# Macaron block: quantized SiLU feed-forward, causal linear attention, feed-forward again

A Trainium2 kernel in raw Bass, and a series of changes to it. Each change is traced through the code, then its result is given.

The kernel runs a feed-forward half, an attention layer and a second feed-forward half over N = B * L / 128 tiles of 128 rows held in `x_sb`. Each layer is a software pipeline: in step `i` every engine's step function works on tiles at fixed distances from `i`, and buffers built as pairs are indexed with `par` and `oth`. PE multiplies into PSUM, VectorE and ScalarE read PSUM and do most of the elementwise work, GPSIMD does further elementwise parts, and DMAs load, transpose and store. Order between instructions comes from semaphores: `ready` waits for the count t + 1, and `freed` waits for t - bufs + 1, both plus `base` in the feed-forward halves, so that a buffer is reused only after its last reader. The Trainium skill's page "PSUM — Partial Sum Buffer" states that the VectorE, ScalarE and GPSIMD queues are strict FIFO, that matmuls complete in program order and that an increment attached to an engine instruction fires when it completes, so a wait on one instruction also covers what that engine issued earlier.

## The inputs

The reference program's inputs, by name, type and shape:

~~~text
L0_attn_x: float32 [16, 1024, 256]
L0_attn_Wqkv: float32 [768, 256]
L0_attn_bqkv: float32 [768]
L0_attn_Wout: float32 [256, 256]
L0_attn_bout: float32 [256]
L0_attn_gamma: float32 [256]
L0_attn_beta: float32 [256]
L0_ffn_w_gate: float32 [704, 256]
L0_ffn_w_up: float32 [704, 256]
L0_ffn_w_down: float32 [256, 704]
~~~

## The kernel

This version passes the check below. Parts that the changes do not touch are left out, as marked.

~~~python
from contextlib import ExitStack
from dataclasses import dataclass
from typing import Callable
import math
import concourse.bass as bass
from concourse import mybir
F32 = mybir.dt.float32
F16 = mybir.dt.float16
BF16 = mybir.dt.bfloat16
I16 = mybir.dt.int16
I32 = mybir.dt.int32
ALU = mybir.AluOpType
ACT = mybir.ActivationFunctionType
AXX = mybir.AxisListType.X
RMAX = bass.bass_isa.ReduceOp.max
P = 128
D = 256
DC = D // P
INNER = 704
SUB = P // 2
BLK = 16
XB = D // BLK
HB = INNER // BLK
HEADS, E = 16, 16
LN_EPS = 1e-5
FEAT_EPS = 1e-4
MIN_SCALE = 1e-12
EXP_MASK = 0x7F800000
HALF_MIN = 2.0 ** -14
TO_CODE = 1.5 * 2.0 ** 32
RPOW2_BITS = float((2 * 127 + 14) << 23)
WS = 2.0 ** 13
HL = 2 * INNER
HLC = HL // P
HIC = -(-INNER // P)
GU_SLICES = [(0, 512), (512, 1024), (1024, 2 * INNER)]
def blocks(ap):
    return ap.rearrange("p (b k) -> p b k", k=BLK)
def over_block(ap, n):
    return ap.unsqueeze(2).to_broadcast([ap.shape[0], n, BLK])
def column(ap, t):
    return ap[:, bass.ds(t, 1)]
def valid(t, n):
    return not isinstance(t, int) or 0 <= t < n
TURN = 8
ATTN_TURN = 4
def in_order(eng, step, first, end):
    for i in range(first, end):
        step(eng, i, i % 2)
def in_turns(eng, step, first, end, turn):
    with eng.Fori(first, end - turn + 1, turn) as i:
        for k in range(turn):
            step(eng, i + k, (first + k) % 2)
FIRST, DEPTH = 12, 6
def stages(eng, N, ffn_0, attn, ffn_1, ffn_ahead=6):
    first, ahead = FIRST, 4
    def loop_end(n_ahead, begin, turn):
        return begin + (N - n_ahead - begin) // turn * turn
# ... lines 59 to 72 left out
def macaron(nc, x, wqkv, bqkv, wout, bout, gamma, beta, wg, wu, wd, out):
    B, L, _ = x.shape
    N = B * L // P
    CH = L // P
    x_t = x.rearrange("b (c p) d -> (b c) p d", p=P)
    out_t = out.rearrange("b (c p) d -> (b c) p d", p=P)
    with ExitStack() as whole:
        def sem(name):
            return whole.enter_context(nc.semaphore(name))
        def sbuf(name, shape, dt=F32, scope=whole):
            return scope.enter_context(nc.sbuf_tensor(name, shape, dt))
# ... lines 84 to 95 left out
        A = attention_constants(sbuf, N)
        area = (nc.sbuf_base + 31) // 32 * 32
        sbuf("stage_area", [P, (nc.sbuf_usable_end - nc.sbuf_base) // 4 - 16])
        def at(name, offset, shape, dt=F32):
            return nc.alloc_sbuf_tensor_at(name, shape, dt, offset=area + offset)
# ... lines 101 to 265 left out
def prepare_ffn(nc, sem, scratch, wg, wu, wd, wgu_hi, wgu_lo, wd_hi, wd_lo, unscale, ident, ident16, minus_half, eps, minus_one, offsets):
    COLS = DC * INNER
    NB = COLS // BLK
    RT = INNER // SUB
    GATE_UP, DOWN = (0, 1), 2
    PREPARED = 9
    with ExitStack() as scope:
# ... lines 273 to 292 left out
        first_tile = scope.enter_context(nc.psum_tensor("ps_first_tile", [P, 3, 512]))
        ps = scope.enter_context(nc.psum_tensor("ps_prep", [P, 5, 1024], F16))
# ... lines 295 to 303 left out
        def load_gate_up(sp):
            for w, src in zip(GATE_UP, (wg, wu)):
                for kc in range(DC):
                    sp.dma_start(raw[w][kc * SUB:(kc + 1) * SUB].rearrange("p (t k) -> p t k", t=RT),
                                 src[:, kc * P:(kc + 1) * P].rearrange("(t p) k -> p t k", p=SUB)).then_inc(loaded[w], 16)
        def load_down(sp):
            sp.dma_start(raw[DOWN].rearrange("p (t k) -> p t k", t=DC), wd.rearrange("(t p) k -> p t k", p=P)).then_inc(loaded[DOWN], 16)
# ... lines 311 to 328 left out
        def mark(ins):
            nonlocal n_step
            n_step += 1
            ins.then_inc(step, 1)
        def then(dve, ins):
            mark(ins)
            dve.wait_ge(step, n_step)
# ... lines 336 to 344 left out
        def quotients(pool, w):
            pool.wait_ge(inv_ready, w + 1)
            nc.gpsimd.tensor_tensor(blocks(raw[w]), blocks(raw[w]), over_block(inv[w], NB), ALU.mult).then_inc(y_ready, 1)
# ... lines 348 to 369 left out
        def by_chunk(w):
            return raw[w].rearrange("p (c h) -> p c h", c=DC) if w == DOWN else raw[w]
# ... lines 372 to 397 left out
        def all_powers(pe, n):
            pe.wait_ge(diag_ready, n + 1)
            nc.tensor.matmul(ps_tops[n][1], ones, diag[n], start=True, stop=True).then_inc(pow_ready, 1)
# ... lines 401 to 420 left out
        def turn_lo(sp):
            sp.wait_ge(lo_ready[DOWN], 1)
            for t in range(DC):
                sp.dma_start_transpose(wd_lo[:, :, t * P:(t + 1) * P], lo_down[:, t, :]).then_inc(turned, 16)
        def down_turned(eng):
            eng.wait_ge(turned, 3 * DC * 16)
# ... lines 427 to 433 left out
        def from_bank(s):
            return ps[:, s % 3, 0:len(sets[s][2]) * P].rearrange("p (t c j) -> p c t j", c=DC, j=SUB)
        def copies_hi(act):
            for s in range(4):
                act.wait_ge(set_turned, s + 1)
                nc.scalar.activation(sets[s][3], from_bank(s), ACT.Copy).then_inc(hi_copied, 1)
        def copies_lo(dve):
            for s in range(4, 8):
                dve.wait_ge(set_turned, s + 1)
                nc.vector.tensor_copy(sets[s][3], from_bank(s)).then_inc(lo_copied, 1)
        def drained(eng):
            eng.wait_ge(hi_copied, 4)
            eng.wait_ge(lo_copied, 4)
# ... lines 447 to 449 left out
FFN_SEMS = ("added", "neg_mean", "var", "var_eps", "rstd", "shift", "xn", "x_scale_hi", "x_scale_lo", "x_split", "turn", "xT_even", "xT_odd",
            "gate_done", "up_done", "silu", "h", "h_scale_hi", "h_unscale", "h_scale_lo", "h_split", "hT_even", "hT_odd",
            "down_done", "h_top", "h_pow2", "h_rpow2", "amax", "scale", "inv", "y", "quarter", "odd", "q")
X_AHEAD = 4
W = INNER + D
# ... lines 455 to 463 left out
FFN_PLACES = (ffn_places(hT=(0, 2816), h_hl=(5632, 8448), q=(11264, 13184), hx=(15104, 18944), y=22784, quarter=26624, odd=28544, silu=30464, xT=(33280, 34304),
# ... lines 465 to 467 left out
def ffn(nc, S, T, at, N, half, x_sb, x_t, out_t, wgu_hi, wgu_lo, wd_hi, wd_lo, unscale, minus_half, eps, minus_one, offsets,
        x_loaded, attn_added, stored):
    base, round_base = half * N, half * (N + X_AHEAD)
    with ExitStack() as scope:
        place = FFN_PLACES[half]
        def sb(name, shape, dt=F32):
            return at(f"ffn{half}_{name}", place[name], shape, dt)
        def pair(name, shape, dt=F32):
            return [at(f"ffn{half}_{name}{j}", place[name][j], shape, dt) for j in range(2)]
        def psum(name, shape, dt=F32):
            return scope.enter_context(nc.psum_tensor(f"ffn{half}_{name}", shape, dt))
# ... lines 479 to 506 left out
        def ready(eng, name, t, k=1, per=1):
            eng.wait_ge(S[name], (t + base) * per + k)
        def freed(eng, name, t, bufs, per=1):
            before = t + base - bufs + 1
            if not (isinstance(before, int) and before <= 0):
                eng.wait_ge(S[name], before * per)
        def turned(eng, name, t, par):
            eng.wait_ge(S[name + ("_even", "_odd")[par]], (t + base - par) * 8 + 16)
        def turned_before(eng, name, t, par):
            if not (isinstance(t + base, int) and t + base < 2):
                turned(eng, name, t - 2, par)
        def round_ready(eng, name, r):
            eng.wait_ge(S[name], r + X_AHEAD + round_base + 1)
        def round_freed(eng, name, r, bufs):
            before = r + X_AHEAD + round_base - bufs + 1
            if not (isinstance(before, int) and before <= 0):
                eng.wait_ge(S[name], before)
        def in_round(r):
            if not valid(r, N) and not valid(r + X_AHEAD, N):
                return None
            return slice(0 if valid(r, N) else INNER, W if valid(r + X_AHEAD, N) else INNER)
        def blocks_in(cols):
            return slice(cols.start // BLK, cols.stop // BLK)
# ... lines 530 to 555 left out
        def vector_step(dve, i, par):
# ... lines 557 to 559 left out
            if valid(th, N):
                ready(dve, "up_done", th)
                ready(dve, "silu", th)
                nc.vector.scalar_tensor_tensor(hx[par][:, 0:INNER], ps_gu[par][:, INNER:2 * INNER], unscale[:, 1:2], silu[:], ALU.mult, ALU.mult).then_inc(S["h"], 1)
            if valid(tx - 1, N):
                ready(dve, "x_scale_hi", tx - 1)
                nc.vector.tensor_tensor(x_scale_lo[oth][:], scale[oth][:, HB:], x_scale_hi[oth][:], ALU.subtract).then_inc(S["x_scale_lo"], 1)
            if front:
                if valid(th, N):
                    ready(dve, "h", th)
                if valid(tx, N):
                    ready(dve, "xn", tx)
                nc.vector.tensor_reduce(amax[:, blocks_in(front)], blocks(hx[par][:, front]), AXX, ALU.max, apply_absolute_value=True).then_inc(S["amax"], 1)
            if valid(th - 1, N):
                ready(dve, "h_scale_hi", th - 1)
                nc.vector.scalar_tensor_tensor(h_scale_lo[oth][:], scale[oth][:, 0:HB], h_rpow2[oth][:], h_scale_hi[oth][:], ALU.mult, ALU.subtract).then_inc(S["h_scale_lo"], 1)
            if front:
                round_ready(dve, "amax", i)
                if valid(th, N):
                    freed(dve, "h_scale_hi", th, 2)
                at = blocks_in(front)
                nc.vector.tensor_scalar(scale[par][:, at], amax[:, at], 1.0 / (6.0 * HALF_MIN), MIN_SCALE / HALF_MIN, ALU.mult, ALU.max).then_inc(S["scale"], 1)
            if valid(ta, N):
                ready(dve, "down_done", ta)
                ready(dve, "h_unscale", ta)
                nc.vector.scalar_tensor_tensor(x_sb[:, ta, :], ps_down[:, 0:D], column(h_unscale, ta), x_sb[:, ta, :], ALU.mult, ALU.add).then_inc(S["added"], 1)
            if front:
                round_ready(dve, "scale", i)
                nc.vector.reciprocal(inv[:, at], scale[par][:, at]).then_inc(S["inv"], 1)
            if valid(tx, N):
                freed(dve, "x_split", tx, 2)
                nc.vector.tensor_scalar(x_scale_hi[par][:], amax[:, HB:], 1.0 / (6.0 * HALF_MIN), MIN_SCALE / HALF_MIN, ALU.mult, ALU.max).then_inc(S["x_scale_hi"], 1)
            if valid(th, N):
                nc.vector.tensor_reduce(h_top[:], scale[par][:, 0:HB], AXX, ALU.max).then_inc(S["h_top"], 1)
            if back:
                round_ready(dve, "odd", i - 1)
                if valid(th - 1, N):
                    freed(dve, "h_split", th - 1, 2)
                if valid(tx - 1, N):
                    freed(dve, "x_split", tx - 1, 2)
                nc.vector.tensor_scalar(q[oth][:, back].bitcast(I16), odd[:, back].bitcast(I16), TO_CODE, TO_CODE, ALU.add, ALU.subtract).then_inc(S["q"], 1)
            if valid(th, N):
                ready(dve, "h_top", th)
# ... lines 603 to 605 left out
                round_ready(dve, "inv", i)
                round_freed(dve, "quarter", i, 1)
                nc.vector.tensor_tensor(blocks(y[:, front]), blocks(hx[par][:, front]), over_block(inv[:, at], at.stop - at.start), ALU.mult).then_inc(S["y"], 1)
            if valid(th, N):
                ready(dve, "h_pow2", th)
                nc.vector.tensor_scalar(h_rpow2[par][:].bitcast(I32), h_pow2[par][:].bitcast(I32), -1.0, RPOW2_BITS, ALU.mult, ALU.add).then_inc(S["h_rpow2"], 1)
        def gpsimd_step(pool, i, par):
            th, tx, ts = i - 2, i + 2, i + 5
            oth = 1 - par
            if valid(ts, N):
                ready(pool, "var", ts)
                freed(pool, "xn", ts, 2)
                nc.gpsimd.tensor_tensor(rstd[oth][:], var[oth][:], eps[:], ALU.add).then_inc(S["var_eps"], 1)
            if valid(tx, N):
                round_ready(pool, "q", i - 2)
                ready(pool, "x_scale_lo", tx)
                turned_before(pool, "xT", tx, par)
                nc.gpsimd.tensor_tensor(blocks(x_hl[par][:, 0:D]), blocks(q[par][:, INNER:]), over_block(x_scale_hi[par][:], XB), ALU.mult)
            if valid(ts, N):
                ready(pool, "var_eps", ts)
                nc.gpsimd.tensor_tensor(rstd[oth][:], rstd[oth][:], minus_half[:, 0:1], ALU.pow).then_inc(S["rstd"], 1)
            if valid(tx, N):
                nc.gpsimd.tensor_tensor(blocks(x_hl[par][:, D:]), blocks(q[par][:, INNER:]), over_block(x_scale_lo[par][:], XB), ALU.mult).then_inc(S["x_split"], 1)
            if valid(ts, N):
                ready(pool, "rstd", ts)
                pool.sem_inc(S["turn"], 1)
                nc.gpsimd.tensor_scalar(shift[oth][:], neg_mean[oth][:], 16.0, rstd[oth][:], ALU.mult, ALU.mult).then_inc(S["shift"], 1)
            if valid(th, N):
                round_ready(pool, "q", i - 2)
                ready(pool, "h_scale_lo", th)
                turned_before(pool, "hT", th, par)
                nc.gpsimd.tensor_tensor(blocks(h_hl[par][:, 0:INNER]), blocks(q[par][:, 0:INNER]), over_block(h_scale_hi[par][:], HB), ALU.mult)
                nc.gpsimd.tensor_tensor(blocks(h_hl[par][:, INNER:]), blocks(q[par][:, 0:INNER]), over_block(h_scale_lo[par][:], HB), ALU.mult).then_inc(S["h_split"], 1)
        def scalar_step(act, i, par):
            oth = 1 - par
            tg, ts, tm, tn = i, i - 1, i + 6, i + 5
            back = in_round(i - 1)
            if valid(tg, N):
                ready(act, "gate_done", tg)
                freed(act, "h", tg, 1)
                nc.scalar.activation(silu[:], ps_gu[par][:, 0:INNER], ACT.Silu, scale=unscale[:, 0:1]).then_inc(S["silu"], 1)
            if back:
                round_ready(act, "y", i - 1)
                round_freed(act, "odd", i - 1, 1)
                nc.scalar.activation(quarter[:, back], y[:, back], ACT.Identity, bias=offsets[:, 0:1], scale=4.0 / HALF_MIN).then_inc(S["quarter"], 1)
            if valid(tm, N):
                if half == 1 and isinstance(tm, int) and tm == 0:
                    for even_odd in ("_even", "_odd"):
                        act.wait_ge(T["xT" + even_odd], N * 8)
                if half == 0:
                    act.wait_ge(x_loaded, (tm + 1) * 16)
                else:
                    act.wait_ge(attn_added, tm + 1)
                freed(act, "shift", tm, 2)
                nc.scalar.activation(scaled_x[:], x_sb[:, tm, :], ACT.Copy, scale=-1.0 / (16.0 * D), accum_out=neg_mean[par][:]).then_inc(S["neg_mean"], 1)
            if valid(tm, N):
                ready(act, "neg_mean", tm)
                freed(act, "var_eps", tm, 2)
            if valid(ts, N):
                ready(act, "h_rpow2", ts)
                freed(act, "h_split", ts, 2)
                nc.scalar.activation(h_scale_hi[oth][:], scale[oth][:, 0:HB], ACT.Copy, scale=h_rpow2[oth][:]).then_inc(S["h_scale_hi"], 1)
                nc.scalar.activation(column(h_unscale, ts), h_pow2[oth][:], ACT.Copy, scale=unscale[:, 2:3]).then_inc(S["h_unscale"], 1)
            if valid(tm, N):
                nc.scalar.activation(squares[par][:], x_sb[:, tm, :], ACT.Square, bias=neg_mean[par][:], scale=1.0 / 16.0, accum_out=var[par][:]).then_inc(S["var"], 1)
            if valid(tn, N):
                if half == 1 and isinstance(tn, int) and tn < 2:
                    act.wait_ge(T["v_done"], N)
                    act.wait_ge(T["k_odd"], N + tn - 1)
                ready(act, "shift", tn)
                round_freed(act, "y", i + 1, 2)
            if back:
                round_ready(act, "quarter", i - 1)
                round_freed(act, "q", i - 1, 1)
                if half == 1 and isinstance(i, int) and i == 1 - X_AHEAD:
                    act.wait_ge(T["num_done"], N)
                nc.scalar.activation(odd[:, back], quarter[:, back], ACT.Identity, bias=offsets[:, 1:2], scale=HALF_MIN / 4.0).then_inc(S["odd"], 1)
            if valid(tn, N):
                nc.scalar.activation(hx[oth][:, INNER:], x_sb[:, tn, :], ACT.Identity, bias=shift[oth][:], scale=rstd[oth][:]).then_inc(S["xn"], 1)
        def tensor_step(pe, i, par):
            tg, td = i, i - 4
            if valid(tg, N):
                if half == 1 and isinstance(tg, int) and tg == 0:
                    pe.wait_ge(T["kv_first"], N)
                    pe.wait_ge(T["o_ready"], N)
                turned(pe, "xT", tg, par)
                freed(pe, "silu", tg, 2)
                freed(pe, "h", tg, 2)
                terms = [(c, wgu_hi, c % DC) for c in range(2 * DC)] + [(c, wgu_lo, c) for c in range(DC)]
                for s, (a, b) in enumerate(GU_SLICES):
                    for n, (c, w, k) in enumerate(terms):
                        last = nc.tensor.matmul(ps_gu[par][:, a:b], xT[par][:, c, :], w[:, k, a:b], start=(n == 0), stop=(n == len(terms) - 1))
                    if s == 1:
                        last.then_inc(S["gate_done"], 1)
                last.then_inc(S["up_done"], 1)
            if valid(td, N):
                if half == 1 and isinstance(td, int) and td == 0:
                    pe.wait_ge(T["z_gamma"], N)
                turned(pe, "hT", td, par)
                freed(pe, "added", td, 1)
                terms = [(c, wd_hi) for c in range(HLC)] + [(c, wd_lo) for c in range(HIC)]
                for n, (c, w) in enumerate(terms):
                    last = nc.tensor.matmul(ps_down[:, 0:D], hT[par][:, c, :], w[:, c, :], start=(n == 0), stop=(n == len(terms) - 1))
                last.then_inc(S["down_done"], 1)
        return Programs(sync_step, vector_step, gpsimd_step, scalar_step, tensor_step)
ATTN_SEMS = ("sums", "stats", "var", "rstd", "shift", "xn", "x_hi", "x_split", "turn", "xT_even", "xT_odd", "qk_done", "relu", "exp", "feat", "k_even", "k_odd",
             "q_feat", "q_rows", "v_done", "v_nat", "v_own", "v_eo_even", "v_eo_odd", "kT_done", "k_nat", "scores_done", "masked", "kv_done", "kv_first", "kv_second",
             "mid", "before", "num_done", "den", "rden", "o_ready", "o_hi", "o_split", "oT_even", "oT_odd", "proj_done",
             "z_sums", "z_stats", "z_gamma", "x_beta", "consts", "w_turned")
PAIRS = P // (2 * E)
VW = E + 1
QT = 3 * DC
@dataclass
# ... lines 719 to 738 left out
    def sb(name, shape, dt=F32):
        return sbuf("attn_" + name, shape, dt)
# ... lines 741 to 744 left out
ATTN_PLACES = {"o": 8352, "oT": (1024, 2048), "o_hl": (9376, 4096), "mid": (5632, 6176), "before": (6720, 7264), "first": 7808, "second": 11264, "k_nat": 12352, "zg": 13376,
# ... lines 746 to 749 left out
def attention(nc, S, at, N, x_sb, A, ident, minus_half, eps, F, attn_added, set_up):
    unscale, o_scale, one, rows, causal, diag, even, odd, of_pair, of_pair_eps, eps2, own, ones3, bout3, feat_eps, keep = (
        A.unscale, A.o_scale, A.one, A.rows, A.causal, A.diag, A.even, A.odd, A.of_pair, A.of_pair_eps, A.eps2, A.own, A.ones3, A.bout3, A.feat_eps, A.keep)
    with ExitStack() as scope:
        def sb(name, shape, dt=F32):
            return at("attn_" + name, ATTN_PLACES[name], shape, dt)
        def pair(name, shape, dt=F32):
            return [at(f"attn_{name}{j}", ATTN_PLACES[name][j], shape, dt) for j in range(2)]
        def psum(name, shape, dt=F32):
            return scope.enter_context(nc.psum_tensor("attn_" + name, shape, dt))
# ... lines 760 to 789 left out
        def ready(eng, name, t, k=1, per=1):
            eng.wait_ge(S[name], t * per + k)
        def freed(eng, name, t, bufs, per=1):
            before = t - bufs + 1
            if not (isinstance(before, int) and before <= 0):
                eng.wait_ge(S[name], before * per)
        def last_turned(eng, name):
            eng.wait_ge(F[name], N * 8)
        def half(s):
            return slice(s * SUB, (s + 1) * SUB)
        def quarter(u):
            return slice(u * SUB // 2, (u + 1) * SUB // 2)
        ps_kT, ps_v = ps_kT_first[:, 0:D], ps_v_second[:, 0:D]
        WIDE = DC * PAIRS * VW
        num = ps_num[:, :, 0:WIDE].rearrange("p g (h w) -> p g h w", w=VW)
        def half_state(s):
            return (ps_kT_first, ps_v_second)[s][:, D:D + WIDE]
        def by_head(ap):
            return ap.rearrange("p c k w -> p (c k) w")
        def own_head():
            return own[:].rearrange("p c k -> p (c k)").unsqueeze(2).to_broadcast([P, DC * PAIRS, VW])
        def placed(eng, t, par):
            eng.wait_ge(S[("v_eo_even", "v_eo_odd")[par]], (t - par) * 16 + 32)
        def turned(eng, name, t, par):
            eng.wait_ge(S[name + ("_even", "_odd")[par]], (t - par) * 8 + 16)
        def turned_before(eng, name, t, par):
            if not (isinstance(t, int) and t < 2):
                turned(eng, name, t - 2, par)
        def sync_step(sp, i, par):
            tx, tv, to, oth = i + 3, i + 1, i - 1, 1 - par
            even_odd = ("_even", "_odd")[oth]
            if valid(tv, N):
# ... lines 822 to 825 left out
                for a in range(2):
                    sp.dma_start(v_eo[oth][half(a), 1 - a, a], v_nat[oth][half(1 - a), a]).then_inc(S["v_eo" + even_odd], 16)
            if valid(to, N):
                ready(sp, "o_split", to)
# ... lines 830 to 839 left out
        def vector_step(dve, i, par):
            oth = 1 - par
            ts, tf, tm, tz, ta = i + 4, i + 1, i - 1, i - 3, i - 4
            if valid(ts, N):
                if isinstance(ts, int) and ts == 0:
                    dve.wait_ge(S["consts"], CONSTS)
                dve.wait_ge(F["added"], ts + 1)
                freed(dve, "stats", ts, 1)
                freed(dve, "shift", ts, 2)
                nc.vector.bn_stats(bn6[:], x_sb[:, ts, :]).then_inc(S["sums"], 1)
            if valid(tz, N):
                ready(dve, "proj_done", tz)
                freed(dve, "z_stats", tz, 1)
                if not (isinstance(tz, int) and tz < 2):
                    dve.wait_ge(S["rstd"], tz + 5)
                nc.vector.bn_stats(z_bn6[:], ps_z[:, 0:D]).then_inc(S["z_sums"], 1)
            if valid(tm, N):
                ready(dve, "scores_done", tm)
                nc.vector.tensor_tensor(scores[:].rearrange("p g c s j q -> p (g c s j) q"), ps_sc[:].rearrange("p g c s j q -> p (g c s j) q"),
                                        causal[:].unsqueeze(1).to_broadcast([P, 4 * PAIRS, SUB]), ALU.mult).then_inc(S["masked"], 1)
            if valid(tz, N):
                ready(dve, "z_sums", tz)
            if valid(ts, N):
                ready(dve, "sums", ts)
            if valid(tz, N) or valid(ts, N):
                dve.sem_inc(S["turn"], 1)
            if valid(tz, N):
                nc.vector.bn_aggr(mv[oth][:, 2:4], z_bn6[:]).then_inc(S["z_stats"], 1)
            if valid(ts, N):
                nc.vector.bn_aggr(mv[par][:, 0:2], bn6[:]).then_inc(S["stats"], 1)
            if valid(ta, N):
                ready(dve, "x_beta", ta)
                dve.wait_ge(S["rstd"], ta + 7)
                ready(dve, "z_gamma", ta)
                nc.vector.scalar_tensor_tensor(x_sb[:, ta, :], zg[:], rstd[par][:, 1:2], x_sb[:, ta, :], ALU.mult, ALU.add).then_inc(attn_added, 1)
            if valid(i, N) and not (isinstance(i, int) and i == 0):
                ready(dve, "mid", tm)
                ready(dve, "kv_second", tm)
                freed(dve, "num_done", i, 2)
                nc.vector.scalar_tensor_tensor(by_head(before[par][:]), by_head(mid[oth][:]), column(keep, i), by_head(second[:]), ALU.mult, ALU.add).then_inc(S["before"], 1)
            if valid(tz, N):
                ready(dve, "z_stats", tz)
                if valid(ta, N):
                    dve.wait_ge(attn_added, ta + 1)
                nc.vector.scalar_tensor_tensor(zg[:], ps_z[:, 0:D], mv[oth][:, 2:3], rows[:, 1, :], ALU.subtract, ALU.mult).then_inc(S["z_gamma"], 1)
            if valid(tm, N):
                ready(dve, "num_done", tm)
                nc.vector.tensor_scalar(den[:].rearrange("p (g h) -> p g h", g=2), num[:, :, :, E], 4.0 * FEAT_EPS, o_scale[:, 2:3], ALU.add, ALU.mult).then_inc(S["den"], 1)
            if valid(tf, N):
                ready(dve, "exp", tf)
                nc.vector.scalar_tensor_tensor(expo[oth][:], ps_qk[:], unscale[:, 0:1], expo[oth][:], ALU.mult, ALU.max).then_inc(S["feat"], 1)
            if valid(tm, N):
                ready(dve, "den", tm)
                nc.vector.reciprocal(rden[:], den[:]).then_inc(S["rden"], 1)
            if valid(tm, N):
                ready(dve, "rden", tm)
                freed(dve, "o_split", tm, 1)
                if isinstance(tm, int) and tm == 0:
                    last_turned(dve, "hT_odd")
                nc.vector.tensor_tensor(o[:].rearrange("p (g h e) -> p g h e", g=2, e=E), num[:, :, :, 0:E],
                                        rden[:].rearrange("p (g h) -> p g h", g=2).unsqueeze(3).to_broadcast([P, 2, HEADS // 2, E]), ALU.mult).then_inc(S["o_ready"], 1)
            if valid(i, N) and not (isinstance(i, int) and i == N - 1):
                ready(dve, "kv_done", i)
                freed(dve, "before", i, 1)
                nc.vector.scalar_tensor_tensor(by_head(second[:]), half_state(1).rearrange("p (h w) -> p h w", w=VW), column(keep, i + 1), own_head(), ALU.mult, ALU.mult).then_inc(S["kv_second"], 1)
            if valid(i, N):
                ready(dve, "kv_done", i)
                freed(dve, "mid", i, 1)
                if isinstance(i, int) and i == 0:
                    last_turned(dve, "hT_even")
                nc.vector.tensor_tensor(by_head(first[:]), half_state(0).rearrange("p (h w) -> p h w", w=VW), own_head(), ALU.mult).then_inc(S["kv_first"], 1)
        def gpsimd_step(pool, i, par):
            oth = 1 - par
            tn, tx, tm, to, tb, tz = i + 3, i + 2, i - 1, i - 2, i - 3, i - 3
            if isinstance(i, int) and i == -1:
                pool.wait_ge(F["q"], N + X_AHEAD)
                for j in range(2):
                    nc.gpsimd.memset(v_nat[j][:], 1.0).then_inc(set_up, 1)
                    nc.gpsimd.memset(v_eo[j][:], 0.0).then_inc(set_up, 1)
            if isinstance(i, int) and i == 1:
                last_turned(pool, "hT_even")
                nc.gpsimd.memset(before[0][:], 0.0).then_inc(set_up, 1)
                pool.wait_ge(set_up, 5)
            if isinstance(tn, int) and tn == 0:
                pool.wait_ge(S["consts"], CONSTS)
                for j in range(2):
                    nc.gpsimd.memset(x_hl[j][:, D - 1:D], 1.0)
                    nc.gpsimd.memset(x_hl[j][:, 2 * D - 1:], 0.0)
            if valid(i, N):
                ready(pool, "feat", i)
                freed(pool, "scores_done", i, 2)
                pool.sem_inc(S["turn"], 1)
                k = expo[par][:, DC:2 * DC, :].rearrange("p c (s t) -> p c s t", s=2)
                nc.gpsimd.tensor_scalar(k_eo[par][:, :, :, 0, :], k, FEAT_EPS, even[:], ALU.add, ALU.mult).then_inc(S["k_even"], 1)
                nc.gpsimd.tensor_scalar(k_eo[par][:, :, :, 1, :], k, FEAT_EPS, odd[:], ALU.add, ALU.mult).then_inc(S["k_odd"], 1)
            if valid(to, N):
                ready(pool, "o_hi", to)
                nc.gpsimd.tensor_tensor(o_hl[par][:, D:], o[:], o_hl[par][:, 0:D], ALU.subtract).then_inc(S["o_split"], 1)
            if valid(tm, N):
                ready(pool, "kv_first", tm)
                if not (isinstance(tm, int) and tm == 0):
                    pool.wait_ge(S["before"], tm)
                freed(pool, "num_done", tm, 2)
                nc.gpsimd.tensor_tensor(by_head(mid[oth][:]), by_head(before[oth][:]), by_head(first[:]), ALU.add).then_inc(S["mid"], 1)
            if valid(tx, N):
                ready(pool, "x_hi", tx)
                nc.gpsimd.tensor_tensor(x_hl[par][:, D:2 * D - 1], xn[:, 0:D - 1], x_hl[par][:, 0:D - 1], ALU.subtract).then_inc(S["x_split"], 1)
            both = slice(0 if valid(tn, N) else 1, 2 if valid(tz, N) else 1)
            if valid(tn, N):
                ready(pool, "stats", tn)
                freed(pool, "xn", tn, 2)
            if valid(tz, N):
                ready(pool, "z_stats", tz)
                if not (isinstance(tz, int) and tz < 2):
                    pool.wait_ge(attn_added, tz - 1)
            if valid(tn, N) or valid(tz, N):
                nc.gpsimd.tensor_tensor(rstd[oth][:, both], mv[oth][:].rearrange("p (s two) -> p s two", two=2)[:, both, 1], eps2[:, both], ALU.add).then_inc(S["var"], 1)
                pool.wait_ge(S["var"], i + 4)
                nc.gpsimd.tensor_tensor(rstd[oth][:, both], rstd[oth][:, both], minus_half[:, both], ALU.pow).then_inc(S["rstd"], 1)
            if valid(tn, N):
                pool.wait_ge(S["rstd"], i + 4)
                pool.sem_inc(S["turn"], 1)
                nc.gpsimd.tensor_scalar(shift[oth][:], mv[oth][:, 0:1], -1.0, rstd[oth][:, 0:1], ALU.mult, ALU.mult).then_inc(S["shift"], 1)
            if valid(tb, N):
                nc.gpsimd.tensor_tensor(x_sb[:, tb, :], x_sb[:, tb, :], rows[:, 2, :], ALU.add).then_inc(S["x_beta"], 1)
        def scalar_step(act, i, par):
            oth = 1 - par
            tn, tf, to = i + 3, i + 1, i - 2
            if valid(to, N):
                ready(act, "o_ready", to)
                turned_before(act, "oT", to, par)
                nc.scalar.activation(o_hl[par][:, 0:D], o[:], ACT.Copy).then_inc(S["o_hi"], 1)
            if valid(i, N):
                ready(act, "feat", i)
                freed(act, "num_done", i, 2)
                nc.scalar.activation(q_feat[par][:], expo[par][:, 0:DC, :], ACT.Identity, bias=feat_eps[:]).then_inc(S["q_feat"], 1)
                for j in range(2):
                    last = nc.scalar.activation(q_rows[par][:, :, j, :], expo[par][:, 0:DC, :], ACT.Identity, bias=of_pair_eps[:, j:j + 1], scale=of_pair[:, j:j + 1])
                last.then_inc(S["q_rows"], 1)
            if valid(tf, N):
                if isinstance(tf, int) and tf == 0:
                    act.wait_ge(S["consts"], CONSTS)
                    act.wait_ge(F["q"], N + X_AHEAD)
                ready(act, "qk_done", tf)
                freed(act, "q_feat", tf, 2)
                freed(act, "q_rows", tf, 2)
                freed(act, "k_odd", tf, 2)
                freed(act, "kT_done", tf, 2)
                nc.scalar.activation(expo[oth][:], ps_qk[:], ACT.Relu, bias=one[:], scale=unscale[:, 1:2]).then_inc(S["relu"], 1)
                if isinstance(tf, int) and tf == 0:
                    act.wait_ge(set_up, 4)
                ready(act, "v_done", tf)
                freed(act, "kv_done", tf, 2)
                if not (isinstance(tf, int) and tf < 2):
                    placed(act, tf - 2, oth)
                nc.scalar.activation(v_nat[oth][:].rearrange("p a j w -> p (a j) w")[:, :, 0:E], blocks(ps_v), ACT.Copy, scale=unscale[:, 0:1]).then_inc(S["v_nat"], 1)
                ready(act, "relu", tf)
                nc.scalar.activation(expo[oth][:], expo[oth][:], ACT.Exp, scale=-1.0).then_inc(S["exp"], 1)
            if valid(i, N):
                ready(act, "kT_done", i)
                freed(act, "kv_done", i, 1)
                if isinstance(i, int) and i == 0:
                    act.wait_ge(F["h_split"], N)
                nc.scalar.activation(k_nat[:], ps_kT, ACT.Identity, bias=feat_eps[:]).then_inc(S["k_nat"], 1)
            if valid(tf, N):
                ready(act, "v_nat", tf)
                freed(act, "num_done", tf, 2)
                for a in range(2):
                    last = nc.scalar.activation(v_eo[oth][half(a), a, a], v_nat[oth][half(a), a], ACT.Copy)
                last.then_inc(S["v_own"], 1)
            if valid(tn, N):
                ready(act, "shift", tn)
                freed(act, "x_split", tn, 1)
                nc.scalar.activation(xn[:], x_sb[:, tn, :], ACT.Identity, bias=shift[oth][:], scale=rstd[oth][:, 0:1]).then_inc(S["xn"], 1)
            if valid(tn, N):
                ready(act, "xn", tn)
                turned_before(act, "xT", tn, oth)
                nc.scalar.activation(x_hl[oth][:, 0:D - 1], xn[:, 0:D - 1], ACT.Copy).then_inc(S["x_hi"], 1)
        def three_terms(aT):
            return [(aT[:, c], w, c % DC) for c, w in [(c, A.w_hi) for c in range(2 * DC)] + [(c, A.w_lo) for c in range(DC)]]
        def tensor_step(pe, i, par):
            oth = 1 - par
            tf, tn, to = i + 1, i - 1, i - 2
            if valid(tf, N):
# ... lines 1024 to 1029 left out
                terms = three_terms(xT[oth])
                for col in range(2 * DC):
                    for n, (aT, w, k) in enumerate(terms):
                        last = nc.tensor.matmul(ps_qk[:, col, :], w[:, col, k], aT, start=(n == 0), stop=(n == len(terms) - 1))
                last.then_inc(S["qk_done"], 1)
            if valid(i, N):
                ready(pe, "feat", i)
                freed(pe, "kv_first", i, 1)
                for c in range(DC):
                    last = nc.tensor.transpose(ps_kT[:, c * P:(c + 1) * P], expo[par][:, DC + c, :], ident[:])
                last.then_inc(S["kT_done"], 1)
            if valid(tf, N):
                if valid(i, N):
                    ready(pe, "v_nat", i)
                    if not (isinstance(i, int) and i == 0):
                        pe.wait_ge(S["kv_second"], i)
                for n, (aT, w, k) in enumerate(terms):
                    last = nc.tensor.matmul(ps_v.rearrange("p (t m) -> p t m", t=DC), aT, w[:, 2 * DC:QT, k], start=(n == 0), stop=(n == len(terms) - 1))
                last.then_inc(S["v_done"], 1)
            if valid(tn, N):
                if isinstance(tn, int) and tn == 0:
                    pe.wait_ge(F["y"], N + X_AHEAD)
                ready(pe, "mid", tn)
                if not (isinstance(tn, int) and tn == 0):
                    pe.wait_ge(S["before"], tn)
                ready(pe, "q_feat", tn)
                placed(pe, tn, oth)
                ready(pe, "v_own", tn)
                ready(pe, "masked", tn)
                freed(pe, "o_ready", tn, 1)
            if valid(i, N):
                ready(pe, "k_odd", i)
                ready(pe, "q_rows", i)
                freed(pe, "masked", i, 1)
            if valid(tn, N):
                for c in range(DC):
                    for r in range(PAIRS):
                        for u in range(4):
                            s, m = u // 2, u % 2
                            h = c * PAIRS + r % 2 * 2
                            nc.tensor.matmul(num[quarter(u), r // 2, h:h + 2, :], scores[:, r // 2, c, s, r % 2, quarter(m)], v_eo[oth][:, s, :, c * PAIRS + r, :],
                                             start=(c == 0 and r % 2 == 0), stop=False, skip_group_check=True)
                for c in range(DC):
                    for s, st in enumerate((before, mid)):
                        for g in range(2):
                            last = nc.tensor.matmul(num[half(s), g, c * PAIRS:(c + 1) * PAIRS, :], q_feat[oth][half(g), c, half(s)], st[oth][half(g), c],
                                                    start=False, stop=True, skip_group_check=True)
                last.then_inc(S["num_done"], 1)
            if valid(i, N):
                for c in range(DC):
                    for s in range(2):
                        for a in range(2):
                            for g in range(2):
                                last = nc.tensor.matmul(ps_sc[half(a), g, c, s], k_eo[par][half(g), c, s, a], q_rows[par][half(g), c, :, half(s)], start=True, stop=True)
                last.then_inc(S["scores_done"], 1)
            if valid(i, N):
                ready(pe, "k_nat", i)
                pe.sem_inc(S["turn"], 1)
                ready(pe, "v_nat", i + 1 if valid(tf, N) else i)
                if not valid(tf, N):
                    pe.wait_ge(S["kv_second"], N - 1)
                pe.sem_inc(S["turn"], 1)
                for c in range(DC):
                    for g in range(2):
                        for s in range(2):
                            j = c * PAIRS + g * 2
                            own_v = v_nat[par][half(s), :, j:j + 2, :].rearrange("p a j w -> p j a w")
                            last = nc.tensor.matmul(half_state(s)[half(g), c * PAIRS * VW:(c + 1) * PAIRS * VW].rearrange("p (j a w) -> p j a w", a=2, w=VW),
                                                    k_nat[half(s), c * P + g * SUB:c * P + (g + 1) * SUB], own_v, start=True, stop=True)
                last.then_inc(S["kv_done"], 1)
            if valid(to, N):
                if isinstance(to, int) and to == 0:
# ... lines 1102 to 1106 left out
                for n, (aT, w, k) in enumerate(terms):
                    last = nc.tensor.matmul(ps_z[:, 0:D].rearrange("p (t m) -> p t m", t=DC), aT, w[:, QT:, k], start=False, stop=(n == len(terms) - 1))
                last.then_inc(S["proj_done"], 1)
        return Programs(sync_step, vector_step, gpsimd_step, scalar_step, tensor_step)
CONSTS = 14
def prepare_attention(nc, sem, S, scratch, CH, wqkv, bqkv, wout, bout, gamma, beta, ident, top, all_powers_at, A):
# ... lines 1113 to 1135 left out
    LOADS = 5 + 2 * DC + 2 * (HEADS // 2)
# ... lines 1137 to 1144 left out
    def load_v(sp, first, end):
        for j in range(first, end):
            pair_of = slice(2 * D + j * 2 * E, 2 * D + (j + 1) * 2 * E)
            sp.dma_start(raw[j * E:(j + 1) * E, 2 * DC:QT, :], wqkv[pair_of].rearrange("(a e) k -> e a k", a=2)).then_inc(loaded, 16)
            sp.dma_start(bias_in[j * E:(j + 1) * E, 2 * DC:QT], bqkv[pair_of].rearrange("(a e) -> e a", a=2), allow_slow_non_contiguous=True).then_inc(loaded, 16)
    def load_rows(sp):
        for j, v in enumerate((bout, gamma, beta)):
            sp.dma_start(rows[:, j, :], v.unsqueeze(0).to_broadcast([P, D])).then_inc(loaded, 16)
# ... lines 1153 to 1158 left out
    def turned(sp):
        sp.wait_ge(S["w_turned"], 64)
# ... lines 1161 to 1178 left out
    def masks(act):
        act.wait_ge(causal_ready, 1)
        for a in range(2):
            at = slice(a * SUB, (a + 1) * SUB)
            nc.scalar.activation(A.causal[at], causal_all[at, at], ACT.Copy).then_inc(done, 1)
# ... lines 1184 to 1190 left out
    def mark(ins):
        nonlocal n_step
        n_step += 1
        ins.then_inc(step, 1)
    def then(dve, ins):
        mark(ins)
        dve.wait_ge(step, n_step)
# ... lines 1198 to 1211 left out
    def tops_made(pe):
        pe.wait_ge(top_ready, 1)
    def take_powers(dve):
        mark(nc.vector.tensor_copy(pow2, all_powers_at[:, 0:2]))
# ... lines 1216 to 1235 left out
    def lower(pool):
        for w, at in enumerate(parts):
            pool.wait_ge(hi_ready, w + 1)
            nc.gpsimd.tensor_tensor(lo[:, at], raw_all[:, at], hi[:, at], ALU.subtract).then_inc(split, 1)
# ... lines 1240 to 1262 left out
_INS = ["L0_attn_x", "L0_attn_Wqkv", "L0_attn_bqkv", "L0_attn_Wout", "L0_attn_bout", "L0_attn_gamma", "L0_attn_beta",
        "L0_ffn_w_gate", "L0_ffn_w_up", "L0_ffn_w_down"]
def kernel(**inputs):
# ... lines 1266 to 1271 left out
    for name in _INS:
        a = _np.ascontiguousarray(inputs[name])
        arrays[f"in_{name}"] = a
        args.append(nc.dram_tensor(f"in_{name}", a.shape, _mybir.dt.from_np(a.dtype), kind="ExternalInput").ap())
    shape = arrays["in_L0_attn_x"].shape
    args.append(nc.dram_tensor("out", shape, _mybir.dt.float32, kind="ExternalOutput").ap())
# ... lines 1278 to 1281 left out
~~~

## The check

Each version is built for the chip and then run in the instruction-level simulator with its race detector on. The run must end, and the outputs must be finite and agree with the reference within bounds. A version can fail by a data race (a PSUM bank conflict among them), a semaphore race, a deadlock, NaN or inf, wrong values, a read of memory that it has not written, or a refusal by the build. The simulator fills memory that was never written with NaN and refuses most reads of bytes that still belong to an earlier tile.

## Change 1, to the kernel above

~~~diff
--- before.py
+++ after.py
@@ -861,17 +861,15 @@
                 ready(dve, "z_sums", tz)
             if valid(ts, N):
                 ready(dve, "sums", ts)
-            if valid(tz, N) or valid(ts, N):
-                dve.sem_inc(S["turn"], 1)
-            if valid(tz, N):
-                nc.vector.bn_aggr(mv[oth][:, 2:4], z_bn6[:]).then_inc(S["z_stats"], 1)
-            if valid(ts, N):
-                nc.vector.bn_aggr(mv[par][:, 0:2], bn6[:]).then_inc(S["stats"], 1)
             if valid(ta, N):
                 ready(dve, "x_beta", ta)
                 dve.wait_ge(S["rstd"], ta + 7)
                 ready(dve, "z_gamma", ta)
                 nc.vector.scalar_tensor_tensor(x_sb[:, ta, :], zg[:], rstd[par][:, 1:2], x_sb[:, ta, :], ALU.mult, ALU.add).then_inc(attn_added, 1)
+            if valid(tz, N):
+                nc.vector.bn_aggr(mv[oth][:, 2:4], z_bn6[:]).then_inc(S["z_stats"], 1)
+            if valid(ts, N):
+                nc.vector.bn_aggr(mv[par][:, 0:2], bn6[:]).then_inc(S["stats"], 1)
             if valid(i, N) and not (isinstance(i, int) and i == 0):
                 ready(dve, "mid", tm)
                 ready(dve, "kv_second", tm)
@@ -879,8 +877,6 @@
                 nc.vector.scalar_tensor_tensor(by_head(before[par][:]), by_head(mid[oth][:]), column(keep, i), by_head(second[:]), ALU.mult, ALU.add).then_inc(S["before"], 1)
             if valid(tz, N):
                 ready(dve, "z_stats", tz)
-                if valid(ta, N):
-                    dve.wait_ge(attn_added, ta + 1)
                 nc.vector.scalar_tensor_tensor(zg[:], ps_z[:, 0:D], mv[oth][:, 2:3], rows[:, 1, :], ALU.subtract, ALU.mult).then_inc(S["z_gamma"], 1)
             if valid(tm, N):
                 ready(dve, "num_done", tm)
~~~

In attention's `vector_step` the two `bn_aggr` calls move below the `x_sb` update that signals `attn_added`, and both the `turn` increment and the `attn_added` wait ahead of the `zg` write are dropped. Two things are to be checked: whether every overwrite of `zg` is ordered after the `x_sb` update that reads it, and whether the `x_beta` and `rstd` waits never depend on the delayed `bn_aggr` results.

`zg` is one buffer. In step `i` the `x_sb` update reads it for tile `ta = i - 4`, and the write signalled by `z_gamma` refills it for `tz = i - 3`. That write stands behind `ready(dve, "z_stats", tz)`, which wants a count of `i - 2`. The increment that reaches it belongs to this step's `bn_aggr` into `mv[oth][:, 2:4]`, now issued after the update. VectorE's queue is strict FIFO and the increment fires on completion, so the wait covers the update's read. At `i = 3` tile 0 is written with no earlier reader.

`ready(dve, "x_beta", ta)` wants `i - 3`, and `dve.wait_ge(S["rstd"], ta + 7)` wants `i + 3`. `gpsimd_step` adds one `rstd` per step from step -3 on, so both counts come from its step `i - 1`. There it needs `stats` of tile `i + 2` and `z_stats` of tile `i - 4`, made by `vector_step` `i - 2` and `i - 1`. The calls delayed in step `i` make tiles `i + 4` and `i - 3`, so no circle forms.

Verdict: it passes the check.

Result: the version passed the check.

## Change 2, to the kernel above

This one passes the check and is taken as given; a later change starts from it.

~~~diff
--- before.py
+++ after.py
@@ -609,34 +609,35 @@
             if valid(th, N):
                 ready(dve, "h_pow2", th)
                 nc.vector.tensor_scalar(h_rpow2[par][:].bitcast(I32), h_pow2[par][:].bitcast(I32), -1.0, RPOW2_BITS, ALU.mult, ALU.add).then_inc(S["h_rpow2"], 1)
-        def gpsimd_step(pool, i, par):
+        def gpsimd_step(pool, i, phase):
+            par = phase % 2
             th, tx, ts = i - 2, i + 2, i + 5
             oth = 1 - par
             if valid(ts, N):
                 ready(pool, "var", ts)
                 freed(pool, "xn", ts, 2)
                 nc.gpsimd.tensor_tensor(rstd[oth][:], var[oth][:], eps[:], ALU.add).then_inc(S["var_eps"], 1)
+                ready(pool, "var_eps", ts)
+                nc.gpsimd.tensor_tensor(rstd[oth][:], rstd[oth][:], minus_half[:, 0:1], ALU.pow).then_inc(S["rstd"], 1)
+            if valid(ts, N):
+                ready(pool, "rstd", ts)
             if valid(tx, N):
                 round_ready(pool, "q", i - 2)
                 ready(pool, "x_scale_lo", tx)
                 turned_before(pool, "xT", tx, par)
                 nc.gpsimd.tensor_tensor(blocks(x_hl[par][:, 0:D]), blocks(q[par][:, INNER:]), over_block(x_scale_hi[par][:], XB), ALU.mult)
             if valid(ts, N):
-                ready(pool, "var_eps", ts)
-                nc.gpsimd.tensor_tensor(rstd[oth][:], rstd[oth][:], minus_half[:, 0:1], ALU.pow).then_inc(S["rstd"], 1)
+                nc.gpsimd.tensor_scalar(shift[oth][:], neg_mean[oth][:], 16.0, rstd[oth][:], ALU.mult, ALU.mult).then_inc(S["shift"], 1)
             if valid(tx, N):
                 nc.gpsimd.tensor_tensor(blocks(x_hl[par][:, D:]), blocks(q[par][:, INNER:]), over_block(x_scale_lo[par][:], XB), ALU.mult).then_inc(S["x_split"], 1)
-            if valid(ts, N):
-                ready(pool, "rstd", ts)
-                pool.sem_inc(S["turn"], 1)
-                nc.gpsimd.tensor_scalar(shift[oth][:], neg_mean[oth][:], 16.0, rstd[oth][:], ALU.mult, ALU.mult).then_inc(S["shift"], 1)
             if valid(th, N):
                 round_ready(pool, "q", i - 2)
                 ready(pool, "h_scale_lo", th)
                 turned_before(pool, "hT", th, par)
                 nc.gpsimd.tensor_tensor(blocks(h_hl[par][:, 0:INNER]), blocks(q[par][:, 0:INNER]), over_block(h_scale_hi[par][:], HB), ALU.mult)
                 nc.gpsimd.tensor_tensor(blocks(h_hl[par][:, INNER:]), blocks(q[par][:, 0:INNER]), over_block(h_scale_lo[par][:], HB), ALU.mult).then_inc(S["h_split"], 1)
-        def scalar_step(act, i, par):
+        def scalar_step(act, i, phase):
+            par = phase % 2
             oth = 1 - par
             tg, ts, tm, tn = i, i - 1, i + 6, i + 5
             back = in_round(i - 1)
@@ -682,7 +683,8 @@
                 nc.scalar.activation(odd[:, back], quarter[:, back], ACT.Identity, bias=offsets[:, 1:2], scale=HALF_MIN / 4.0).then_inc(S["odd"], 1)
             if valid(tn, N):
                 nc.scalar.activation(hx[oth][:, INNER:], x_sb[:, tn, :], ACT.Identity, bias=shift[oth][:], scale=rstd[oth][:]).then_inc(S["xn"], 1)
-        def tensor_step(pe, i, par):
+        def tensor_step(pe, i, phase):
+            par = phase % 2
             tg, td = i, i - 4
             if valid(tg, N):
                 if half == 1 and isinstance(tg, int) and tg == 0:
@@ -882,12 +884,12 @@
                 if valid(ta, N):
                     dve.wait_ge(attn_added, ta + 1)
                 nc.vector.scalar_tensor_tensor(zg[:], ps_z[:, 0:D], mv[oth][:, 2:3], rows[:, 1, :], ALU.subtract, ALU.mult).then_inc(S["z_gamma"], 1)
+            if valid(tf, N):
+                ready(dve, "exp", tf)
+                nc.vector.scalar_tensor_tensor(expo[oth][:], ps_qk[:], unscale[:, 0:1], expo[oth][:], ALU.mult, ALU.max).then_inc(S["feat"], 1)
             if valid(tm, N):
                 ready(dve, "num_done", tm)
                 nc.vector.tensor_scalar(den[:].rearrange("p (g h) -> p g h", g=2), num[:, :, :, E], 4.0 * FEAT_EPS, o_scale[:, 2:3], ALU.add, ALU.mult).then_inc(S["den"], 1)
-            if valid(tf, N):
-                ready(dve, "exp", tf)
-                nc.vector.scalar_tensor_tensor(expo[oth][:], ps_qk[:], unscale[:, 0:1], expo[oth][:], ALU.mult, ALU.max).then_inc(S["feat"], 1)
             if valid(tm, N):
                 ready(dve, "den", tm)
                 nc.vector.reciprocal(rden[:], den[:]).then_inc(S["rden"], 1)
@@ -1033,35 +1035,27 @@
                         last = nc.tensor.matmul(ps_qk[:, col, :], w[:, col, k], aT, start=(n == 0), stop=(n == len(terms) - 1))
                 last.then_inc(S["qk_done"], 1)
             if valid(i, N):
-                ready(pe, "feat", i)
+                if not valid(tf, N):
+                    ready(pe, "feat", i)
                 freed(pe, "kv_first", i, 1)
                 for c in range(DC):
                     last = nc.tensor.transpose(ps_kT[:, c * P:(c + 1) * P], expo[par][:, DC + c, :], ident[:])
                 last.then_inc(S["kT_done"], 1)
             if valid(tf, N):
-                if valid(i, N):
-                    ready(pe, "v_nat", i)
-                    if not (isinstance(i, int) and i == 0):
-                        pe.wait_ge(S["kv_second"], i)
                 for n, (aT, w, k) in enumerate(terms):
                     last = nc.tensor.matmul(ps_v.rearrange("p (t m) -> p t m", t=DC), aT, w[:, 2 * DC:QT, k], start=(n == 0), stop=(n == len(terms) - 1))
                 last.then_inc(S["v_done"], 1)
             if valid(tn, N):
                 if isinstance(tn, int) and tn == 0:
                     pe.wait_ge(F["y"], N + X_AHEAD)
+                placed(pe, tn, oth)
                 ready(pe, "mid", tn)
-                if not (isinstance(tn, int) and tn == 0):
-                    pe.wait_ge(S["before"], tn)
-                ready(pe, "q_feat", tn)
-                placed(pe, tn, oth)
-                ready(pe, "v_own", tn)
+            if valid(i, N):
+                if not valid(tn, N):
+                    ready(pe, "k_odd", i)
+                ready(pe, "q_rows", i)
+            if valid(tn, N):
                 ready(pe, "masked", tn)
-                freed(pe, "o_ready", tn, 1)
-            if valid(i, N):
-                ready(pe, "k_odd", i)
-                ready(pe, "q_rows", i)
-                freed(pe, "masked", i, 1)
-            if valid(tn, N):
                 for c in range(DC):
                     for r in range(PAIRS):
                         for u in range(4):
@@ -1084,10 +1078,6 @@
                 last.then_inc(S["scores_done"], 1)
             if valid(i, N):
                 ready(pe, "k_nat", i)
-                pe.sem_inc(S["turn"], 1)
-                ready(pe, "v_nat", i + 1 if valid(tf, N) else i)
-                if not valid(tf, N):
-                    pe.wait_ge(S["kv_second"], N - 1)
                 pe.sem_inc(S["turn"], 1)
                 for c in range(DC):
                     for g in range(2):
~~~

## Change 3, on top of change 1

~~~diff
--- before.py
+++ after.py
@@ -861,15 +861,17 @@
                 ready(dve, "z_sums", tz)
             if valid(ts, N):
                 ready(dve, "sums", ts)
+            if valid(tz, N) or valid(ts, N):
+                dve.sem_inc(S["turn"], 1)
+            if valid(tz, N):
+                nc.vector.bn_aggr(mv[oth][:, 2:4], z_bn6[:]).then_inc(S["z_stats"], 1)
+            if valid(ts, N):
+                nc.vector.bn_aggr(mv[par][:, 0:2], bn6[:]).then_inc(S["stats"], 1)
             if valid(ta, N):
                 ready(dve, "x_beta", ta)
                 dve.wait_ge(S["rstd"], ta + 7)
                 ready(dve, "z_gamma", ta)
                 nc.vector.scalar_tensor_tensor(x_sb[:, ta, :], zg[:], rstd[par][:, 1:2], x_sb[:, ta, :], ALU.mult, ALU.add).then_inc(attn_added, 1)
-            if valid(tz, N):
-                nc.vector.bn_aggr(mv[oth][:, 2:4], z_bn6[:]).then_inc(S["z_stats"], 1)
-            if valid(ts, N):
-                nc.vector.bn_aggr(mv[par][:, 0:2], bn6[:]).then_inc(S["stats"], 1)
             if valid(i, N) and not (isinstance(i, int) and i == 0):
                 ready(dve, "mid", tm)
                 ready(dve, "kv_second", tm)
~~~

The change moves both `bn_aggr` calls back, with a restored `turn` increment, above the `x_sb` update in attention's `vector_step`, leaving no `attn_added` wait before `zg` is rewritten. Two things are to be checked: whether each `bn_aggr` runs only after the `z_sums` or `sums` count it needs, and whether the wait on `z_stats` orders the write of `zg` after the `x_sb` update that reads it.

`ready(dve, "z_sums", tz)` and `ready(dve, "sums", ts)` still stand above the two calls. They want `tz + 1` and `ts + 1`, and each `bn_stats` adds one per tile, so both `bn_aggr` calls read finished statistics.

`zg` is one buffer: in step `i` the update reads tile `ta = i - 4` from it, and the later write stores `tz = i - 3`. VectorE's order is now `bn_aggr` signalling `z_stats`, `bn_aggr` signalling `stats`, the update, the `before` op, the write of `zg`. The write waits for `z_stats` at `i - 2`, reached when the first of these completes, ahead of the update. The `before` op's waits on `mid`, `kv_second` and `num_done` need nothing that VectorE issues after its step `i - 1`. The update announces its end through `attn_added`, which is not awaited here.

The write of `zg` is therefore unordered against the update's read, a data race. The Trainium skill's VectorE page draws the next op after the last input is consumed, but adds that an op that is not held starts earlier, so the outcome on the chip is left open; the check's rule is what is broken.

Verdict: it fails with a data race.

Result: the version failed with a data race.

~~~text
RaceCondition: Single-core race (core 0)
WRITE(attn_zg_175) without proper synchronization with prior op READ(attn_zg_175) which is DVE instruction #1810, but this WRITE is only synchronized with DVE instructions through #1808.
Prior Instruction I-3093 : DVE TensorScalarPtr wait:S[attn_z_gamma]>=1 out=[dt.float32@x_sb_set:[[32768, 128], [1, 256]]] in=[dt.float32@attn_zg_175_set:[[256, 128], [1, 256]], dt.float32@attn_rstd0_138_set+1:[[2, 128], [1, 1]], dt.float32@x_sb_set:[[32768, 128], [1, 256]]] op0=AluOpType.mult reverse0=False op1=AluOpType.add reverse1=False apply_transpose=False is_tensor_scalar_addr=False is_scalar_tensor_tensor=True is_tensor_tensor_scan=False negate_second_output=False  update:S[attn_added]++1
[cut]
~~~

## Change 4, on top of change 2

This one passes the check and is taken as given; later changes start from it.

~~~diff
--- before.py
+++ after.py
@@ -609,35 +609,34 @@
             if valid(th, N):
                 ready(dve, "h_pow2", th)
                 nc.vector.tensor_scalar(h_rpow2[par][:].bitcast(I32), h_pow2[par][:].bitcast(I32), -1.0, RPOW2_BITS, ALU.mult, ALU.add).then_inc(S["h_rpow2"], 1)
-        def gpsimd_step(pool, i, phase):
-            par = phase % 2
+        def gpsimd_step(pool, i, par):
             th, tx, ts = i - 2, i + 2, i + 5
             oth = 1 - par
             if valid(ts, N):
                 ready(pool, "var", ts)
                 freed(pool, "xn", ts, 2)
                 nc.gpsimd.tensor_tensor(rstd[oth][:], var[oth][:], eps[:], ALU.add).then_inc(S["var_eps"], 1)
-                ready(pool, "var_eps", ts)
-                nc.gpsimd.tensor_tensor(rstd[oth][:], rstd[oth][:], minus_half[:, 0:1], ALU.pow).then_inc(S["rstd"], 1)
-            if valid(ts, N):
-                ready(pool, "rstd", ts)
             if valid(tx, N):
                 round_ready(pool, "q", i - 2)
                 ready(pool, "x_scale_lo", tx)
                 turned_before(pool, "xT", tx, par)
                 nc.gpsimd.tensor_tensor(blocks(x_hl[par][:, 0:D]), blocks(q[par][:, INNER:]), over_block(x_scale_hi[par][:], XB), ALU.mult)
             if valid(ts, N):
-                nc.gpsimd.tensor_scalar(shift[oth][:], neg_mean[oth][:], 16.0, rstd[oth][:], ALU.mult, ALU.mult).then_inc(S["shift"], 1)
+                ready(pool, "var_eps", ts)
+                nc.gpsimd.tensor_tensor(rstd[oth][:], rstd[oth][:], minus_half[:, 0:1], ALU.pow).then_inc(S["rstd"], 1)
             if valid(tx, N):
                 nc.gpsimd.tensor_tensor(blocks(x_hl[par][:, D:]), blocks(q[par][:, INNER:]), over_block(x_scale_lo[par][:], XB), ALU.mult).then_inc(S["x_split"], 1)
+            if valid(ts, N):
+                ready(pool, "rstd", ts)
+                pool.sem_inc(S["turn"], 1)
+                nc.gpsimd.tensor_scalar(shift[oth][:], neg_mean[oth][:], 16.0, rstd[oth][:], ALU.mult, ALU.mult).then_inc(S["shift"], 1)
             if valid(th, N):
                 round_ready(pool, "q", i - 2)
                 ready(pool, "h_scale_lo", th)
                 turned_before(pool, "hT", th, par)
                 nc.gpsimd.tensor_tensor(blocks(h_hl[par][:, 0:INNER]), blocks(q[par][:, 0:INNER]), over_block(h_scale_hi[par][:], HB), ALU.mult)
                 nc.gpsimd.tensor_tensor(blocks(h_hl[par][:, INNER:]), blocks(q[par][:, 0:INNER]), over_block(h_scale_lo[par][:], HB), ALU.mult).then_inc(S["h_split"], 1)
-        def scalar_step(act, i, phase):
-            par = phase % 2
+        def scalar_step(act, i, par):
             oth = 1 - par
             tg, ts, tm, tn = i, i - 1, i + 6, i + 5
             back = in_round(i - 1)
@@ -683,8 +682,7 @@
                 nc.scalar.activation(odd[:, back], quarter[:, back], ACT.Identity, bias=offsets[:, 1:2], scale=HALF_MIN / 4.0).then_inc(S["odd"], 1)
             if valid(tn, N):
                 nc.scalar.activation(hx[oth][:, INNER:], x_sb[:, tn, :], ACT.Identity, bias=shift[oth][:], scale=rstd[oth][:]).then_inc(S["xn"], 1)
-        def tensor_step(pe, i, phase):
-            par = phase % 2
+        def tensor_step(pe, i, par):
             tg, td = i, i - 4
             if valid(tg, N):
                 if half == 1 and isinstance(tg, int) and tg == 0:
~~~

## Change 5, on top of change 4

~~~diff
--- before.py
+++ after.py
@@ -709,7 +709,7 @@
                 last.then_inc(S["down_done"], 1)
         return Programs(sync_step, vector_step, gpsimd_step, scalar_step, tensor_step)
 ATTN_SEMS = ("sums", "stats", "var", "rstd", "shift", "xn", "x_hi", "x_split", "turn", "xT_even", "xT_odd", "qk_done", "relu", "exp", "feat", "k_even", "k_odd",
-             "q_feat", "q_rows", "v_done", "v_nat", "v_own", "v_eo_even", "v_eo_odd", "kT_done", "k_nat", "scores_done", "masked", "kv_done", "kv_first", "kv_second",
+             "q_feat", "q_rows", "v_done", "v_nat", "v_own", "v_low", "v_eo_even", "v_eo_odd", "kT_done", "k_nat", "scores_done", "masked", "kv_done", "kv_first", "kv_second",
              "mid", "before", "num_done", "den", "rden", "o_ready", "o_hi", "o_split", "oT_even", "oT_odd", "proj_done",
              "z_sums", "z_stats", "z_gamma", "x_beta", "consts", "w_turned")
 PAIRS = P // (2 * E)
@@ -883,11 +883,15 @@
                     dve.wait_ge(attn_added, ta + 1)
                 nc.vector.scalar_tensor_tensor(zg[:], ps_z[:, 0:D], mv[oth][:, 2:3], rows[:, 1, :], ALU.subtract, ALU.mult).then_inc(S["z_gamma"], 1)
             if valid(tf, N):
-                ready(dve, "exp", tf)
-                nc.vector.scalar_tensor_tensor(expo[oth][:], ps_qk[:], unscale[:, 0:1], expo[oth][:], ALU.mult, ALU.max).then_inc(S["feat"], 1)
+                ready(dve, "v_nat", tf)
+                freed(dve, "num_done", tf, 2)
+                nc.vector.tensor_copy(v_eo[oth][half(0), 0, 0], v_nat[oth][half(0), 0]).then_inc(S["v_low"], 1)
             if valid(tm, N):
                 ready(dve, "num_done", tm)
                 nc.vector.tensor_scalar(den[:].rearrange("p (g h) -> p g h", g=2), num[:, :, :, E], 4.0 * FEAT_EPS, o_scale[:, 2:3], ALU.add, ALU.mult).then_inc(S["den"], 1)
+            if valid(tf, N):
+                ready(dve, "exp", tf)
+                nc.vector.scalar_tensor_tensor(expo[oth][:], ps_qk[:], unscale[:, 0:1], expo[oth][:], ALU.mult, ALU.max).then_inc(S["feat"], 1)
             if valid(tm, N):
                 ready(dve, "den", tm)
                 nc.vector.reciprocal(rden[:], den[:]).then_inc(S["rden"], 1)
@@ -1004,9 +1008,7 @@
             if valid(tf, N):
                 ready(act, "v_nat", tf)
                 freed(act, "num_done", tf, 2)
-                for a in range(2):
-                    last = nc.scalar.activation(v_eo[oth][half(a), a, a], v_nat[oth][half(a), a], ACT.Copy)
-                last.then_inc(S["v_own"], 1)
+                nc.scalar.activation(v_eo[oth][half(1), 1, 1], v_nat[oth][half(1), 1], ACT.Copy).then_inc(S["v_own"], 1)
             if valid(tn, N):
                 ready(act, "shift", tn)
                 freed(act, "x_split", tn, 1)
~~~

The change moves the lower-half copy into `v_eo` from `scalar_step` to `vector_step`, signalled by a new semaphore `v_low`, and places `feat` after `den`. Two things are to be checked: whether the `num` matmuls read `v_eo[oth]` only after the copies signalled by `v_low` and `v_own`, and whether `scalar_step` overwrites `v_nat[oth]` only after the vector copy has read it.

The `num` matmuls of PE step `i` read `v_eo[oth]` for `tn = i - 1`. VectorE issues the lower copy of that tile in its step `i - 2`, after `ready(dve, "v_nat", tf)`. `ready(pe, "masked", tn)` waits for an op of `vector_step` `i`, later on the same FIFO queue, so the copy is complete. ScalarE issues the upper copy in its step `i - 2`, ahead of `q_rows` of tile `i - 1`, which PE awaited in step `i - 1`. Before overwriting, `freed(dve, "num_done", tf, 2)` wants `tf - 1`, so tile `tf - 2` of that slot has been read.

In step `i` ScalarE puts tile `i + 1` into `v_nat[oth]` over tile `i - 1`. VectorE copied tile `i - 1` in its step `i - 2`. ScalarE's `ready(act, "feat", i)`, earlier in step `i`, waits for an op of `vector_step` `i - 1`, so that read is over. `freed(act, "kv_done", tf, 2)` and `placed(act, tf - 2, oth)` cover the PE and DMA readers.

No circle forms: `v_nat` of `i + 1` needs `v_done` of `i + 1`, which PE issues ahead of its `num` matmuls, and the copy's `num_done` wait wants the same count `i` as the one before `den`.

Verdict: it passes the check.

Result: the version passed the check.

## Change 6, on top of change 4

~~~diff
--- before.py
+++ after.py
@@ -882,12 +882,12 @@
                 if valid(ta, N):
                     dve.wait_ge(attn_added, ta + 1)
                 nc.vector.scalar_tensor_tensor(zg[:], ps_z[:, 0:D], mv[oth][:, 2:3], rows[:, 1, :], ALU.subtract, ALU.mult).then_inc(S["z_gamma"], 1)
+            if valid(tm, N):
+                ready(dve, "num_done", tm)
+                nc.vector.tensor_scalar(den[:].rearrange("p (g h) -> p g h", g=2), num[:, :, :, E], 4.0 * FEAT_EPS, o_scale[:, 2:3], ALU.add, ALU.mult).then_inc(S["den"], 1)
             if valid(tf, N):
                 ready(dve, "exp", tf)
                 nc.vector.scalar_tensor_tensor(expo[oth][:], ps_qk[:], unscale[:, 0:1], expo[oth][:], ALU.mult, ALU.max).then_inc(S["feat"], 1)
-            if valid(tm, N):
-                ready(dve, "num_done", tm)
-                nc.vector.tensor_scalar(den[:].rearrange("p (g h) -> p g h", g=2), num[:, :, :, E], 4.0 * FEAT_EPS, o_scale[:, 2:3], ALU.add, ALU.mult).then_inc(S["den"], 1)
             if valid(tm, N):
                 ready(dve, "den", tm)
                 nc.vector.reciprocal(rden[:], den[:]).then_inc(S["rden"], 1)
@@ -986,6 +986,15 @@
                 freed(act, "k_odd", tf, 2)
                 freed(act, "kT_done", tf, 2)
                 nc.scalar.activation(expo[oth][:], ps_qk[:], ACT.Relu, bias=one[:], scale=unscale[:, 1:2]).then_inc(S["relu"], 1)
+            if valid(i, N):
+                ready(act, "kT_done", i)
+                freed(act, "kv_done", i, 1)
+                if isinstance(i, int) and i == 0:
+                    act.wait_ge(F["h_split"], N)
+                nc.scalar.activation(k_nat[:], ps_kT, ACT.Identity, bias=feat_eps[:]).then_inc(S["k_nat"], 1)
+            if valid(tf, N):
+                ready(act, "relu", tf)
+                nc.scalar.activation(expo[oth][:], expo[oth][:], ACT.Exp, scale=-1.0).then_inc(S["exp"], 1)
                 if isinstance(tf, int) and tf == 0:
                     act.wait_ge(set_up, 4)
                 ready(act, "v_done", tf)
@@ -993,24 +1002,16 @@
                 if not (isinstance(tf, int) and tf < 2):
                     placed(act, tf - 2, oth)
                 nc.scalar.activation(v_nat[oth][:].rearrange("p a j w -> p (a j) w")[:, :, 0:E], blocks(ps_v), ACT.Copy, scale=unscale[:, 0:1]).then_inc(S["v_nat"], 1)
-                ready(act, "relu", tf)
-                nc.scalar.activation(expo[oth][:], expo[oth][:], ACT.Exp, scale=-1.0).then_inc(S["exp"], 1)
-            if valid(i, N):
-                ready(act, "kT_done", i)
-                freed(act, "kv_done", i, 1)
-                if isinstance(i, int) and i == 0:
-                    act.wait_ge(F["h_split"], N)
-                nc.scalar.activation(k_nat[:], ps_kT, ACT.Identity, bias=feat_eps[:]).then_inc(S["k_nat"], 1)
             if valid(tf, N):
                 ready(act, "v_nat", tf)
                 freed(act, "num_done", tf, 2)
-                for a in range(2):
-                    last = nc.scalar.activation(v_eo[oth][half(a), a, a], v_nat[oth][half(a), a], ACT.Copy)
-                last.then_inc(S["v_own"], 1)
+                nc.scalar.activation(v_eo[oth][half(0), 0, 0], v_nat[oth][half(0), 0], ACT.Copy)
             if valid(tn, N):
                 ready(act, "shift", tn)
                 freed(act, "x_split", tn, 1)
                 nc.scalar.activation(xn[:], x_sb[:, tn, :], ACT.Identity, bias=shift[oth][:], scale=rstd[oth][:, 0:1]).then_inc(S["xn"], 1)
+            if valid(tf, N):
+                nc.scalar.activation(v_eo[oth][half(1), 1, 1], v_nat[oth][half(1), 1], ACT.Copy).then_inc(S["v_own"], 1)
             if valid(tn, N):
                 ready(act, "xn", tn)
                 turned_before(act, "xT", tn, oth)
@@ -1040,6 +1041,8 @@
                     last = nc.tensor.transpose(ps_kT[:, c * P:(c + 1) * P], expo[par][:, DC + c, :], ident[:])
                 last.then_inc(S["kT_done"], 1)
             if valid(tf, N):
+                if isinstance(i, int) and i == 0:
+                    ready(pe, "v_nat", i)
                 for n, (aT, w, k) in enumerate(terms):
                     last = nc.tensor.matmul(ps_v.rearrange("p (t m) -> p t m", t=DC), aT, w[:, 2 * DC:QT, k], start=(n == 0), stop=(n == len(terms) - 1))
                 last.then_inc(S["v_done"], 1)
@@ -1075,7 +1078,10 @@
                                 last = nc.tensor.matmul(ps_sc[half(a), g, c, s], k_eo[par][half(g), c, s, a], q_rows[par][half(g), c, :, half(s)], start=True, stop=True)
                 last.then_inc(S["scores_done"], 1)
             if valid(i, N):
-                ready(pe, "k_nat", i)
+                if valid(tf, N):
+                    ready(pe, "v_nat", tf)
+                else:
+                    ready(pe, "k_nat", i)
                 pe.sem_inc(S["turn"], 1)
                 for c in range(DC):
                     for g in range(2):
~~~

The change puts `den` before `feat`, reorders attention's `scalar_step` to `k_nat`, `exp`, `v_nat` and two `v_eo` copies split around `xn`, and alters `v_nat` and `k_nat` waits in `tensor_step`. Two things are to be checked: whether every write to `ps_v` follows the previous tile's `v_nat` read, and whether the wait before the `kv_done` matmuls guarantees that tile `i` of `k_nat` is complete.

PE step `i` writes tile `i + 1` into `ps_v`, over tile `i`, which ScalarE reads with `v_nat` of `i` in its step `i - 1`. For `i >= 1`, PE passed `ready(pe, "v_nat", tf)` before the `kv_done` matmuls of step `i - 1`, where `tf` was `i`, so the count `i + 1` is already reached. Step -1 has no `kv_done` block because `i` is invalid there, and at `i = 0` the added `ready(pe, "v_nat", i)` supplies the order. That wait needs `v_done` of tile 0, issued in PE step -1, so it can be met.

In scalar step `i` the order is now `k_nat` of `i`, `exp` of `i + 1`, `v_nat` of `i + 1`. ScalarE's queue is strict FIFO, so `ready(pe, "v_nat", tf)` in step `i` covers `k_nat` of `i` and also the read of `ps_v` in the bank that `half_state(1)` shares. At `i = N - 1`, `tf` is invalid and `ready(pe, "k_nat", i)` waits directly; `v_nat` of `N - 1` was awaited one step before. `k_nat` needs `kT_done` of `i`, which PE issues before `v_done` of `i + 1`, so the new ScalarE order closes no circle.

Verdict: it passes the check.

Result: the version passed the check.
